# A change to a kernel

A Trainium2 kernel in raw Bass. Each change is traced through the code before it is run; then its result is given, and at the end why.

## The inputs

From the reference program:

~~~python
kernel_name = 'mk_perceiver_d2_seqx_r8_b15bf7'
~~~

The reference program's inputs, by name, type and shape:

~~~text
x: float32 [1, 64, 128]
ctx_1024: float32 [1, 6272, 128]
L0_xattn_Wq: float32 [128, 128]
L0_xattn_bq: float32 [128]
L0_xattn_Wk: float32 [128, 128]
L0_xattn_bk: float32 [128]
L0_xattn_Wv: float32 [128, 128]
L0_xattn_bv: float32 [128]
L0_xattn_Wo: float32 [128, 128]
L0_xattn_bo: float32 [128]
L0_attn_Wq: float32 [16, 64, 128]
L0_attn_bq: float32 [16, 64]
L0_attn_Wk: float32 [16, 64, 128]
L0_attn_bk: float32 [16, 64]
L0_attn_Wv: float32 [16, 64, 128]
L0_attn_bv: float32 [16, 64]
L0_attn_proj: float32 [1024, 128]
L0_ffn_router_w: float32 [128, 8]
L0_ffn_w1: float32 [8, 128, 128]
L0_ffn_w2: float32 [8, 128, 128]
L0_ffn_shared_gate_up: float32 [128, 256]
L0_ffn_shared_down: float32 [128, 128]
L0_ffn_shared_gate_w: float32 [128, 1]
L1_xattn_Wq: float32 [128, 128]
L1_xattn_bq: float32 [128]
L1_xattn_Wk: float32 [128, 128]
L1_xattn_bk: float32 [128]
L1_xattn_Wv: float32 [128, 128]
L1_xattn_bv: float32 [128]
L1_xattn_Wp: float32 [128, 128]
L1_xattn_bp: float32 [128]
L1_xattn_q_gamma: float32 [8]
L1_xattn_q_beta: float32 [8]
L1_xattn_k_gamma: float32 [8]
L1_xattn_k_beta: float32 [8]
L1_attn_qkv_w: float32 [384, 128]
L1_attn_qkv_b: float32 [384]
L1_attn_proj_w: float32 [128, 128]
L1_attn_proj_b: float32 [128]
L1_ffn_gate_w: float32 [128, 32]
L1_ffn_shared_gate_w: float32 [128, 256]
L1_ffn_shared_up_w: float32 [128, 256]
L1_ffn_shared_down_w: float32 [256, 128]
L1_ffn_routed_gate_w: float32 [32, 128, 256]
L1_ffn_routed_up_w: float32 [32, 128, 256]
L1_ffn_routed_down_w: float32 [32, 256, 128]
~~~

## The kernel

This version passes the check below. Parts that the changes do not touch are left out, as marked.

~~~python
from contextlib import ExitStack
import numpy as np
import concourse.bass as bass
from concourse import mybir
F32 = mybir.dt.float32
F32R = mybir.dt.float32r
U32 = mybir.dt.uint32
ALU = mybir.AluOpType
ACT = mybir.ActivationFunctionType
AX = mybir.AxisListType.X
P = 128
T = 64
D = 128
S = 6272
H = 16
DH = D // H
NG = 4
HG = H // NG
GC = HG * DH
GQ = HG * T
NT = S // P
BT = 4
NB = -(-NT // BT)
CW = BT * P
AUG = DH + 1
SH = 16
SD = 64
NP_ = SH // 2
E0, E1 = 8, 32
F0, F1 = 128, 256
EW = 3 * F1
EPS = 1e-5
XSCALE = DH ** -0.5
HR = 64
HC = GC // 2
LO_Q, SHIFT, LO_K = HC, 2 * HC, 3 * HC
KC = [(0, 2), (2, 4), (4, 7), (7, 10), (10, NB)]
CTX_PIECES = [0, 512, 1536, 3072, 4608, S]
MAXN = 2 * NB
KEYS_AHEAD = 6
STEPS_OF_GROUP = [[0]] + [[b, b + 1] for b in range(1, NB, 2)]
MAX_BANKS = (4, 5, 7)
PROBS = 3
# ... lines 44 to 51 left out
SLOTS = slot_list()
EARLY_SLOTS = 3
# ... lines 54 to 66 left out
STEP_SLOTS = slots_of_steps()
READS_OF_LAYER = NB + len(SLOTS)
def slots_before(l):
    return l * READS_OF_LAYER + NB
STEPS = 2 * (NB + 1)
DONE = {"out": 4, "ln1": 6, "qk": 10, "v": 14, "probs": 16, "z": 16, "ln2": 18, "ffn": 24, "h": STEPS, "ln3": STEPS}
ACT_DONE = {"ln1": 4, "v": 10, "exp": 10, "ln2": 16, "ffn": 18, "ln3": STEPS}
HI_DONE = {"scores": 3, "z": 5, "h": 9, "y": 11}
def v_schedule(c):
    done = [0, 0, 1, 1, 2, 2] + [2 + min(6, -(-2 * n // 3)) + max(0, 3 * (n - 8) // 4) for n in range(NB)] + [NB]
    at = c + KEYS_AHEAD
    return range(done[at - 1] if at else 0, done[at] if c + 1 < NB else NB)
def v_bank(l, c):
    return 2 + c % 2 if l == 0 else c % 4
def width(c):
    return min(CW, S - c * CW)
def tiles(i):
    return min(BT, NT - i * BT)
HE_CHUNKS = [(0, 2), (2, 8), (8, 16), (16, 24), (24, E1)]
FIRST = [("wk0", P, D), ("bk0", P, 1)]
EARLY = [("wv0", P, D), ("wq0x3", P, NG * P), ("bq0x3", P, NG), ("wo0", P, D)]
LATE = [("wqa", P, SH * SD), ("wka", P, SH * SD), ("wva", P, SH * SD), ("proja", P, NP_ * D),
        ("bqa", P, NP_), ("bka", P, NP_), ("bva", P, SH),
        ("w1", P, (E0 + 2) * F0), ("w2", P, E0 * D), ("sdown0", P, D), ("router0", P, E0 + 1)]
CONST = [("ident", P, P), ("avg", P, P), ("sel", P, 2 * AUG), ("fold", P, T), ("hmask", P, HG // 2), ("lowrow", P, 1), ("avgq", P, P),
         ("headmask", P, H), ("causal", P, T), ("iota", P, E1), ("cos", T, DH), ("sin", T, DH),
         ("qgb", P, 2), ("kgb", P, 2), ("x", T, D)]
ROWS = [("bv0", T, D), ("bo0", T, D), ("bv1", T, D), ("bp1", T, D), ("bproj1", T, D), ("bqkv1", T, 3 * D)]
SMALL1 = [("wv1", P, D), ("wp1", P, D), ("wproj1", P, D), ("gate1", P, E1)]
RAW1 = [("wk1", P, D), ("wq1", P, D), ("cen", P, P), ("cenq", P, P), ("cen3", P, NG * P), ("bk1", P, 1), ("bq1x3", P, NG)]
TAIL1 = [("wqkv1", P, 3 * D), ("sgu1", P, 2 * F1), ("sdown1", P, 2 * D)]
PACKS = {"first": FIRST, "early": EARLY, "late": LATE, "const": CONST, "rows": ROWS, "small1": SMALL1, "raw1": RAW1, "tail1": TAIL1}
def words(pack):
    return sum(w for _, _, w in PACKS[pack])
NEAR = (3 * S - words("tail1")) // EW
assert (E1 - NEAR) * EW <= words("first") + words("early") + words("late")
def perceiver(nc, ctxT, packs, experts, out):
    with ExitStack() as ctx:
        def sb(name, shape, dt=F32):
            return ctx.enter_context(nc.sbuf_tensor(name, shape, dt))
        def sem(name):
            return ctx.enter_context(nc.semaphore(name))
        ps = ctx.enter_context(nc.psum_tensor("ps", [P, 8, 512], F32))
        arena = sb("arena", [P, 3 * S])
        ctx_sb, khi, klo = arena[:, 0:S], arena[:, S:2 * S], arena[:, 2 * S:3 * S]
        kst = sb("kst", [P, 2, S], F32R)
        qst = sb("qst", [P, NG, P], F32R)
        vaug = sb("vaug", [P, NT, H, AUG])
        prob = sb("prob", [P, PROBS, 2, BT * P])
        w0 = sb("w0", [P, words("first") + words("early") + words("late")])
        consts = sb("consts", [P, words("const")])
        rows = sb("rows", [T, words("rows")])
        small1 = sb("small1", [P, words("small1")])
        wk1c = sb("wk1c", [P, D])
        wq1c = sb("wq1c", [P, NG * P])
        bk1c = sb("bk1c", [P, 1])
        bk1g = sb("bk1g", [P, 1])
        bq1c = sb("bq1c", [P, NG])
        y = sb("y", [T, D])
        yT2 = sb("yT2", [P, 2 * T])
        attT = sb("attT", [P, T])
        avsb = sb("avsb", [P, GQ])
        eps_col = sb("eps_col", [P, 1])
        mx = sb("mx", [P, 2, NB])
        mneg = sb("mneg", [P, 2])
# ... lines 132 to 138 left out
        view = {}
# ... lines 140 to 143 left out
        for pack, items in PACKS.items():
            t, at = base[pack]
            for name, r, w in items:
                view[name] = t[0:r, at:at + w]
                at += w
        ident = view["ident"]
        yT = yT2[:, 0:T]
        x = view["x"]
        flat = prob.rearrange("p a s b -> p (a s b)")
        scratch = flat[:, 2048:3072]
        q_a, q_b = scratch[:, 0:256], scratch[:, 256:512]
        sa_q, sa_k, sa_s = flat[:, 0:1024], flat[:, 1024:1536], flat[:, 1536:2048]
        sa_pT, sa_v = flat[:, 0:1024], scratch[:, 0:1024]
        s1_qk, s1_r = scratch[0:T, 0:2 * D], scratch[0:T, 2 * D:6 * D]
        s1_v = sa_k[0:T, 0:H * AUG].rearrange("p (h a) -> p h a", a=AUG)
        SL = (E0 + 2) // 2
        f0_sig, f0_h, f0_hT = (flat[:, k * SL * F0:(k + 1) * SL * F0] for k in range(3))
        vflat = vaug.rearrange("p t h a -> p (t h a)")
        f1_mask, f1_x, f1_h1 = (vflat[:, k * E1 * T:(k + 1) * E1 * T].rearrange("p (e q) -> p e q", e=E1) for k in range(3))
# ... lines 163 to 165 left out
        def expert(e):
            return arena[:, e * EW:(e + 1) * EW] if e < NEAR else w0[:, (e - NEAR) * EW:(e - NEAR + 1) * EW]
        in_pack = {n: sem("in_" + n) for n in PACKS}
# ... lines 169 to 173 left out
        ones_set = sem("ones_set")
# ... lines 175 to 183 left out
        q_ready = sem("q_ready")
# ... lines 185 to 202 left out
        def nth(tag):
            return int(tag[2:]) + 1
        def ev(name):
            if name not in once:
                once[name] = sem(name)
            return once[name]
        block = ctx.enter_context(nc.Block())
        def stack_half(queue, l, g, k, p):
            G = NG * l + g
            b0, b1 = KC[k]
            a, b = b0 * CW, min(b1 * CW, S)
            queue.wait_ge(k_split, l * NB + min(b1, NB))
            queue.wait_ge(ones_set, G % 2 + 1)
            if G >= 2:
                queue.wait_ge(scores_done, NB * (G - 2) + b1)
            for r, src in ((0, khi), (LO_Q, khi), (LO_K, klo)):
                to = HR * p + r
                queue.dma_start(kst[to:to + HC, G % 2, a:b].bitcast(F32),
                                src[g * GC + HC * p:g * GC + HC * (p + 1), a:b]).then_inc(in_stack[G % 2][k][p], 16)
        @block.sync
        def _(sp):
            def load(pack):
                t, at = base[pack]
                rmax = max(r for _, r, _ in PACKS[pack])
                sp.dma_start(t[0:rmax, at:at + words(pack)], packs[pack][0:rmax, :]).then_inc(in_pack[pack], 16)
            def stack(l, g, k):
                stack_half(sp, l, g, k, 0)
            def load_experts(i, e0, e1):
                t, at = (arena, e0 * EW) if e0 < NEAR else (w0, (e0 - NEAR) * EW)
                sp.dma_start(t[:, at:at + (e1 - e0) * EW], experts[:, e0 * EW:e1 * EW]).then_inc(in_exp[i], 16)
            def ctx_piece(i):
                a, b = CTX_PIECES[i], CTX_PIECES[i + 1]
                sp.dma_start(ctx_sb[:, a:b], ctxT[:, a:b]).then_inc(in_ctx[i], 16)
            load("first")
            for i in range(len(in_ctx)):
                ctx_piece(i)
                if i == 0:
                    load("early")
            ahead = 2
            for k in range(len(KC) + ahead):
                if k < len(KC):
                    stack(0, 0, k)
                if k >= ahead:
                    stack(0, 1, k - ahead)
            load("raw1")
            load("rows")
            load("small1")
            for g in (2, 3):
                for k in range(len(KC)):
                    stack(0, g, k)
            sp.wait_ge(ev("l1_weights"), 1)
            load("late")
            for g in range(2):
                for k in range(len(KC)):
                    stack(1, g, k)
            sp.wait_ge(ev("ffn0_y"), 1)
            load_experts(1, NEAR, E1)
            sp.wait_ge(v_set, 2 * NB)
            first = S // EW
            load_experts(0, 0, first)
            for g in (2, 3):
                for k in range(len(KC)):
                    stack(1, g, k)
            for s in range(2):
                for k in range(len(KC)):
                    for p in range(2):
                        sp.wait_ge(in_stack[s][k][p], 48 * 4)
            load("tail1")
            load_experts(2, first, NEAR)
            sp.wait_ge(ev("out_ready"), 1)
            sp.dma_start(out, x).then_inc(out_stored, 16)
            sp.wait_ge(out_stored, 16)
        @block.gpsimd
        def _(pool):
            def stack(l, g, k):
                stack_half(pool, l, g, k, 1)
            for s in range(2):
                nc.gpsimd.memset(kst[:, s, :].bitcast(F32), 1.0).then_inc(ones_set, 1)
                pool.wait_ge(ones_set, s + 1)
            nc.gpsimd.memset(vaug[:, :, :, DH], 1.0).then_inc(v_ones, 1)
            pool.wait_ge(v_ones, 1)
            ahead = 2
            for k in range(len(KC) + ahead):
                if k < len(KC):
                    stack(0, 0, k)
                if k >= ahead:
                    stack(0, 1, k - ahead)
            for g in (2, 3):
                for k in range(len(KC)):
                    stack(0, g, k)
            pool.wait_ge(av_done, NG * NB)
            nc.gpsimd.memset(flat[:, 0:1024], 0.0).then_inc(ev("qbd_zero"), 1)
            pool.wait_ge(ev("qbd_zero"), 1)
            for c in range(NB):
                a, b = c * CW, c * CW + width(c)
                pool.wait_ge(k_rstd, c + 1)
                nc.gpsimd.tensor_tensor(klo[:, a:b], klo[:, a:b], khi[:, a:b], ALU.mult).then_inc(k_scaled, 1)
                for k, (_, b1) in enumerate(KC):
                    if c == min(b1 + 2, NB - 1):
                        stack(1, 0, k)
            for g in range(1, NG):
                for k in range(len(KC)):
                    stack(1, g, k)
        @block.scalar
        def _(act):
            n = [0]
            def link(ins):
                n[0] += 1
                ins.then_inc(act_step, 1)
                act.wait_ge(act_step, n[0])
            act.dma_start(consts[:, :], packs["const"]).then_inc(in_pack["const"], 16)
            nc.scalar.preload_act_table_set("natural_log_exp_and_others")
            def v_out(l, c):
                k = tiles(c)
                act.wait_ge(v_proj, l * NB + c + 1)
                nc.scalar.activation(vaug[:, BT * c:BT * c + k, :, 0:DH],
                                     ps[:, v_bank(l, c), 0:k * D].rearrange("p (t h d) -> p t h d", t=k, h=H),
                                     ACT.Copy).then_inc(v_set, 1)
            def keys0(c):
                a, b = c * CW, c * CW + width(c)
                act.wait_ge(k_proj, c + 1)
                nc.scalar.activation(khi[:, a:b].bitcast(F32R), ps[:, c % 2, 0:width(c)], ACT.Identity,
                                     bias=view["bk0"]).then_inc(k_full, 1)
# ... lines 326 to 343 left out
            def exps(l):
                for g in range(NG):
                    for i in range(NB):
                        B = (NG * l + g) * NB + i
# ... lines 348 to 354 left out
            def norm_std(tag):
                act.wait_ge(ln_var, nth(tag))
                link(nc.scalar.activation(lnv[:, 0:1], mv[:, 1:2], ACT.Ln, bias=eps_col[0:T, 0:1]))
                nc.scalar.activation(rstd[:, 0:1], lnv[:, 0:1], ACT.Exp, scale=-0.5).then_inc(ln_std, 1)
            act.wait_ge(ev("eps_set"), 1)
            norm_std("ln0")
            act.wait_ge(in_pack["first"], 16)
            for c in range(-KEYS_AHEAD, NB):
                if c + KEYS_AHEAD < NB:
# ... lines 364 to 366 left out
            exps(0)
            act.wait_ge(ev("l1_weights"), 1)
            for s in range(2):
                for k in range(len(KC)):
# ... lines 371 to 395 left out
            for c in range(3):
                v_out(1, c)
            act.wait_ge(ev("q1_var"), 1)
            link(nc.scalar.activation(q_b, ps[:, 6, 256:256 + NG * T], ACT.Ln, bias=eps_col[:, 0:1]))
            nc.scalar.activation(q_b, q_b, ACT.Exp, scale=-0.5).then_inc(ev("q1_std"), 1)
            for c in range(3, NB):
                v_out(1, c)
# ... lines 403 to 418 left out
        def _(dve):
            n = [0]
            def link(ins):
                n[0] += 1
                ins.then_inc(dve_step, 1)
                dve.wait_ge(dve_step, n[0])
            V = nc.vector
            def norm(tag, copies=1):
                link(V.bn_stats(st6[:, :], x))
                V.bn_aggr(mv[:, :], st6[:, :]).then_inc(ln_var, 1)
                dve.wait_ge(ln_var, nth(tag))
                dve.wait_ge(ln_std, nth(tag))
                V.tensor_scalar(y[:, :], x, mv[:, 0:1], rstd[:, 0:1], ALU.subtract, ALU.mult).then_inc(ln_y, 1)
                dve.wait_ge(ln_ps, nth(tag))
                V.tensor_copy(yT2[:, 0:copies * T].rearrange("p (c t) -> p c t", t=T),
                              ps[:, 7, 0:T].unsqueeze(1).to_broadcast([P, copies, T])).then_inc(ln_yT, 1)
            def stack_queries():
                link(V.tensor_copy(q_b.bitcast(F32R), q_a))
                link(V.scalar_tensor_tensor(q_a, q_b, view["lowrow"], q_a, ALU.mult, ALU.add))
                qv = q_a.rearrange("p (g q) -> p g q", g=NG)
                for h in range(HG // 2):
                    last = V.tensor_scalar(qst[:, :, h * T:(h + 1) * T], qv, view["hmask"][:, h:h + 1], None, ALU.mult)
                last.then_inc(q_ready, 1)
            def max_slot(l, s):
                kind, g, m = SLOTS[s]
                bnk = MAX_BANKS[s % 3]
                dve.wait_ge(max_made, slots_before(l) + s + 1)
                if kind == "shift":
                    for p in range(2):
                        r = HR * p + SHIFT
                        last = V.tensor_copy(qst[r:r + 2, g, :], ps[r:r + 2, bnk, p * P:(p + 1) * P])
                    last.then_inc(shift_ready, 1)
                    dve.wait_ge(shift_ready, NG * l + g + 1)
                    dve.sem_inc(max_read, 1)
                    return
                k, p = m // 2, m % 2
                V.reduce_max(mx[:, p, k:k + 1], ps[:, bnk, 0:width(k)], AX).then_inc(max_read, 1)
                if m == MAXN - 1:
                    shift(slots_before(l) + s + 1)
            def max_pair(l, k):
                dve.wait_ge(max_made, l * READS_OF_LAYER + k + 1)
                b0 = 4 + 2 * (k % 2)
                V.tensor_reduce(mx[:, :, k], ps[:, b0:b0 + 2, 0:width(k)], AX, ALU.max).then_inc(max_read, 1)
            def shift(reads):
                dve.wait_ge(max_read, reads)
                link(V.tensor_reduce(mneg[:, :], mx[:, :, :], AX, ALU.max))
                link(V.tensor_scalar(mneg[:, :], mneg[:, :], -1.0, None, ALU.mult))
                link(V.tensor_copy(mhl[:, :, 0].bitcast(F32R), mneg[:, :]))
                V.tensor_tensor(mhl[:, :, 1].bitcast(F32R), mneg[:, :], mhl[:, :, 0], ALU.subtract).then_inc(shift_cols, 1)
            def copy_acc(G):
                dve.wait_ge(av_done, NB * (G + 1))
                if G >= 1:
                    dve.wait_ge(o_ready, G)
                V.tensor_copy(avsb[:, :], ps[:, 6, 0:GQ]).then_inc(acc_copied, 1)
            key_step = [0]
            def keys_until(n):
                for c in range(key_step[0], min(n, NB)):
                    a, b = c * CW, c * CW + width(c)
                    dve.wait_ge(k_scaled, c + 1)
                    V.tensor_scalar(khi[:, a:b].bitcast(F32R), klo[:, a:b], view["kgb"][:, 1:2], None,
                                    ALU.add).then_inc(k_full, 1)
                    dve.wait_ge(k_full, NB + c + 1)
                    V.scalar_tensor_tensor(klo[:, a:b], klo[:, a:b], view["kgb"][:, 1:2], khi[:, a:b],
                                           ALU.add, ALU.subtract).then_inc(k_split, 1)
                    key_step[0] = c + 1
            def split(c):
                a, b = c * CW, c * CW + width(c)
                dve.wait_ge(k_full, c + 1)
                V.scalar_tensor_tensor(klo[:, a:b], ps[:, c % 2, 0:width(c)], view["bk0"], khi[:, a:b],
                                       ALU.add, ALU.subtract).then_inc(k_split, 1)
            def cross(l):
                G0 = NG * l
                for k in range(NB):
                    if l == 0 and k + KEYS_AHEAD < NB:
                        split(k + KEYS_AHEAD)
                    max_pair(l, k)
                shift(slots_before(l))
                for s in range(EARLY_SLOTS):
                    max_slot(l, s)
                for n, slots in enumerate(STEP_SLOTS):
                    g, j = divmod(n, len(STEPS_OF_GROUP))
                    for s in slots:
                        max_slot(l, s)
                    if j == 0 and g >= 1:
                        copy_acc(G0 + g - 1)
                    if l == 0 and g == NG - 1 and j == 1:
                        dve.wait_ge(ev("l1_wkps"), 1)
                        V.tensor_copy(wk1c[:, :], ps[:, 7, 0:D])
                        V.tensor_copy(bk1c[:, :], ps[:, 7, D:D + 1])
                        V.tensor_tensor(bk1g[:, :], ps[:, 7, D:D + 1], view["kgb"][:, 0:1], ALU.mult)
                        V.tensor_copy(bq1c[:, :], ps[:, 7, D + 1:D + 1 + NG]).then_inc(ev("l1_wk"), 1)
                        dve.wait_ge(ev("l1_wqps"), 1)
                        V.tensor_copy(wq1c[:, :], ps[:, 5, :]).then_inc(ev("l1_weights"), 1)
                copy_acc(G0 + NG - 1)
            def cross_out(l, bv, bo, tag):
                dve.wait_ge(o_ready, NG * (l + 1))
                o = ps[0:T, 6, GQ:GQ + H * AUG].rearrange("p (h a) -> p h a", a=AUG)
                link(V.reciprocal(stat[0:T, 0:H], o[:, :, DH]))
                att = y[:, :].rearrange("p (h a) -> p h a", a=DH)
                link(V.tensor_tensor(att, o[:, :, 0:DH], stat[0:T, 0:H].unsqueeze(2).to_broadcast([T, H, DH]), ALU.mult))
                V.tensor_tensor(y[:, :], y[:, :], bv, ALU.add).then_inc(ev(f"{tag}_att"), 1)
                link(V.tensor_tensor(x, x, bo, ALU.add))
                dve.wait_ge(ev(f"{tag}_attps"), 1)
                V.tensor_copy(attT[:, :], ps[:, 6, 0:T]).then_inc(ev(f"{tag}_attT"), 1)
                dve.wait_ge(ev(f"{tag}_proj"), 1)
                link(V.tensor_tensor(x, ps[0:T, 6, 128:256], x, ALU.add))
# ... lines 525 to 531 left out
            def turned(tag, half):
                dve.wait_ge(ev(f"{tag}_pT"), half + 1)
                V.tensor_copy(sa_pT[0:T, half * 512:(half + 1) * 512], ps[0:T, 4 + half, :]).then_inc(ev(f"{tag}_pTs"), 1)
            V.memset(eps_col[:, :], EPS).then_inc(ev("eps_set"), 1)
            V.memset(ps[:, 6, :], 0.0).then_inc(zeroed, 1)
            dve.wait_ge(in_pack["const"], 16)
            norm("ln0")
            dve.wait_ge(in_pack["first"], 16)
            split(0)
            dve.wait_ge(in_pack["early"], 16)
            dve.wait_ge(ev("q0_ps"), 1)
            link(V.tensor_tensor(q_a.rearrange("p (g q) -> p g q", g=NG),
                                 ps[:, 6, 256:256 + NG * T].rearrange("p (g q) -> p g q", g=NG),
                                 view["bq0x3"].unsqueeze(2).to_broadcast([P, NG, T]), ALU.add))
            stack_queries()
            for c in range(1, KEYS_AHEAD):
                split(c)
            cross(0)
            dve.wait_ge(in_pack["rows"], 16)
            cross_out(0, view["bv0"], view["bo0"], "x0")
            norm("ln1")
# ... lines 553 to 559 left out
            V.tensor_tensor(sa_k[:].rearrange("p (j q) -> p j q", q=T), ps[:, 5, :].rearrange("p (j q) -> p j q", q=T),
                            view["bka"].unsqueeze(2).to_broadcast([P, NP_, T]), ALU.add).then_inc(ev("sa0_qk"), 1)
            keys_until(HI_DONE["scores"])
            shifted_scores("sa0")
# ... lines 564 to 573 left out
            V.tensor_tensor(sa_k[:].rearrange("p (h q) -> p h q", h=SH), ps[:, 6, :].rearrange("p (h q) -> p h q", h=SH),
                            view["bva"].unsqueeze(2).to_broadcast([P, SH, T // 2]), ALU.add).then_inc(ev("sa0_zT"), 1)
            dve.wait_ge(ev("sa0_proj"), 1)
            link(V.scalar_tensor_tensor(x, ps[0:T, 7, 0:D], SD ** -0.5, x, ALU.mult, ALU.add))
# ... lines 578 to 581 left out
            link(V.max(stat[:, 24:32], lg))
            V.tensor_scalar(stat[:, 8:9], stat[:, 24:25], -1.0, None, ALU.mult).then_inc(ev("ffn0_negmax"), 1)
            link(V.max_index(idx8[:, :], stat[:, 24:32], lg))
            link(V.tensor_copy(stat[:, 32:34], idx8[:, 0:2]))
# ... lines 586 to 616 left out
            norm("ln3")
            dve.wait_ge(ev("q1_ps"), 1)
            qa3 = q_a.rearrange("p (g q) -> p g q", g=NG)
            link(V.tensor_tensor(qa3, ps[:, 6, 0:NG * T].rearrange("p (g q) -> p g q", g=NG),
                                 bq1c[:, :].unsqueeze(2).to_broadcast([P, NG, T]), ALU.add))
            V.tensor_tensor(q_b, q_a, q_a, ALU.mult).then_inc(ev("q1_sq"), 1)
            keys_until(NB)
            dve.wait_ge(ev("q1_std"), 1)
            link(V.tensor_tensor(q_a, q_a, q_b, ALU.mult))
            link(V.tensor_scalar(q_a, q_a, view["qgb"][:, 0:1], view["qgb"][:, 1:2],
                                 ALU.mult, ALU.add))
            stack_queries()
            cross(1)
            cross_out(1, view["bv1"], view["bp1"], "x1")
            norm("ln4")
            dve.wait_ge(ev("sa1_qkps"), 1)
            link(V.tensor_tensor(s1_qk, ps[0:T, 4, 0:2 * D], view["bqkv1"][:, 0:2 * D], ALU.add))
            qk = s1_qk.rearrange("p (h a) -> p h a", a=DH)
            r1 = s1_r[:, 0:2 * D].rearrange("p (h a) -> p h a", a=DH)
# ... lines 636 to 640 left out
            link(V.tensor_tensor(r2[:, :, half:DH], qk[:, :, 0:half],
                                 view["sin"][:, half:DH].unsqueeze(1).to_broadcast([T, 2 * H, half]), ALU.mult))
            V.tensor_tensor(s1_r[:, 0:2 * D], s1_r[:, 0:2 * D], s1_r[:, 2 * D:4 * D], ALU.add).then_inc(ev("sa1_rope"), 1)
            link(V.tensor_tensor(x, x, view["bproj1"], ALU.add))
            dve.wait_ge(ev("sa1_qkT"), 1)
# ... lines 646 to 653 left out
            V.tensor_tensor(s1_v[:, :, 0:DH], ps[0:T, 5, 0:D].rearrange("p (h a) -> p h a", a=DH),
                            view["bqkv1"][:, 2 * D:3 * D].rearrange("p (h a) -> p h a", a=DH),
                            ALU.add).then_inc(ev("sa1_vs"), 1)
            shifted_scores("sa1")
            turned("sa1", 0)
# ... lines 659 to 684 left out
            link(V.tensor_scalar(stat[0:T, 10:11], stat[0:T, 8:9], 0.5, 0.5, ALU.mult, ALU.add))
            V.tensor_scalar(stat[0:T, 11:12], stat[0:T, 10:11], 0.5, None, ALU.mult).then_inc(ev("top1_score"), 1)
            link(V.tensor_tensor(stat[0:T, 12:13], stat[0:T, 10:11], stat[0:T, 10:11], ALU.mult))
            dve.wait_ge(ev("shared_tanh"), 1)
# ... lines 689 to 692 left out
            EC = 8
# ... lines 694 to 715 left out
            dve.wait_ge(ev("ffn1_out"), 1)
            V.tensor_tensor(x, ps[0:T, 4, 0:D], x, ALU.add).then_inc(ev("out_ready"), 1)
        @block.tensor
        def _(pe):
            mm = nc.tensor.matmul
            def one(out_, lhsT, rhs, start=True, stop=True):
                return mm(out_, lhsT, rhs, start=start, stop=stop, skip_group_check=True)
            key_step = [0]
# ... lines 724 to 731 left out
            def keep_busy(n):
                for _ in range(n):
                    one(ps[:, 0, 0:2 * P], ident, view["sel"][:, 0:1].to_broadcast([P, 2 * P]))
            def yT_of(tag):
                pe.wait_ge(ln_y, nth(tag))
                nc.tensor.transpose(ps[:, 7, 0:T], y[:, :], ident[0:T, 0:T]).then_inc(ln_ps, 1)
                pe.wait_ge(ln_yT, nth(tag))
            def key_chunk(l, c, w):
# ... lines 740 to 747 left out
            def var_chunk(c):
                a, b = c * CW, c * CW + width(c)
                pe.wait_ge(k_sq, c + 1)
                if c >= 2:
                    pe.wait_ge(k_rstd, c - 1)
                one(ps[:, 2 + c % 2, 0:width(c)], view["avg"], khi[:, a:b]).then_inc(k_var, 1)
            def v_chunk(l, c, w):
                ring = 2 if l == 0 else 4
                if c >= ring:
                    pe.wait_ge(v_set, l * NB + c + 1 - ring)
                for t in range(tiles(c)):
                    a = (BT * c + t) * P
                    last = one(ps[:, v_bank(l, c), t * D:(t + 1) * D], ctx_sb[:, a:a + P], w)
                last.then_inc(v_proj, 1)
            def stack_there(G, k):
                for j, (b0, b1) in enumerate(KC):
                    if b0 == k:
                        for p in range(2):
                            pe.wait_ge(in_stack[G % 2][j][p], 48 * (G // 2 + 1))
            def max_scores(G, k, p, bnk):
                a, b = k * CW, k * CW + width(k)
                r = slice(HR * p, HR * (p + 1))
                return one(ps[:, bnk, 0:width(k)], qst[r, G % NG, :], kst[r, G % 2, a:b])
            def max_slot(l, s):
                kind, g, m = SLOTS[s]
                bnk = MAX_BANKS[s % 3]
                if kind == "shift":
                    pe.wait_ge(shift_cols, NG * l + g + 1)
                elif m % 2 == 0:
                    stack_there(NG * l + g, m // 2)
                pe.wait_ge(max_read, slots_before(l) + max(0, s - 2))
                if kind == "shift":
                    for p in range(2):
                        r = HR * p + SHIFT
                        last = one(ps[r:r + 2, bnk, p * P:(p + 1) * P], mhl[:, p, :], ident)
                    last.then_inc(max_made, 1)
                else:
                    max_scores(NG * l + g, m // 2, m % 2, bnk).then_inc(max_made, 1)
# ... lines 786 to 792 left out
            def scores(G, i):
                B = NB * G + i
# ... lines 795 to 804 left out
            def weighted(G, i):
                B = NB * G + i
                g = G % NG
                pe.wait_ge(exp_done, B + 1)
                if i == 0 and G >= 1:
                    pe.wait_ge(acc_copied, G)
                for p in range(2):
                    for t in range(tiles(i)):
                        h = HG * g + 2 * p
                        last = one(ps[32 * t:32 * t + 2 * AUG, 6, p * P:(p + 1) * P],
                                   vaug[:, BT * i + t, h:h + 2, :].rearrange("p h a -> p (h a)"),
                                   prob[:, B % PROBS, p, t * P:(t + 1) * P],
                                   start=(i == 0 and p == 0), stop=(i == NB - 1))
                last.then_inc(av_done, 1)
# ... lines 819 to 826 left out
            def cross(l):
                G0 = NG * l
                for s in range(EARLY_SLOTS):
                    max_slot(l, s)
                before = []
                for n, slots in enumerate(STEP_SLOTS):
                    g, j = divmod(n, len(STEPS_OF_GROUP))
                    here = [(G0 + g, i) for i in STEPS_OF_GROUP[j]]
                    left = list(slots)
                    for G, i in here:
                        scores(G, i)
                        upto = 2 if left and SLOTS[left[0]][0] == "max" else 3
                        for s in left[:upto]:
                            max_slot(l, s)
                        left = left[upto:]
                    for G, i in before:
                        weighted(G, i)
                    for s in left:
                        max_slot(l, s)
                    if j == 1 and g >= 1:
                        gather(G0 + g - 1)
                    if l == 0 and g == NG - 1 and j == 1:
                        pe.wait_ge(in_pack["raw1"], 16)
                        pe.wait_ge(max_read, READS_OF_LAYER)
                        one(ps[:, 7, 0:D], view["wk1"], view["cen"])
                        one(ps[:, 7, D:D + 1], view["cen"], view["bk1"])
                        one(ps[:, 7, D + 1:D + 1 + NG], view["cenq"], view["bq1x3"]).then_inc(ev("l1_wkps"), 1)
                        one(ps[:, 5, :], view["wq1"], view["cen3"]).then_inc(ev("l1_wqps"), 1)
                    before = here
                for G, i in before:
                    weighted(G, i)
                gather(G0 + NG - 1)
            def cross_out(w, tag):
                pe.wait_ge(ev(f"{tag}_att"), 1)
                nc.tensor.transpose(ps[:, 6, 0:T], y[:, :], ident[0:T, 0:T]).then_inc(ev(f"{tag}_attps"), 1)
                pe.wait_ge(ev(f"{tag}_attT"), 1)
                one(ps[0:T, 6, 128:256], attT[:, :], w).then_inc(ev(f"{tag}_proj"), 1)
            def causal_mask():
                one(ps[:, 6, :], ident, view["causal"].unsqueeze(1).to_broadcast([P, 8, T]), stop=False)
            def turn_probs(tag, ready, steps=0, busy=0):
# ... lines 867 to 873 left out
                pe.wait_ge(ev(f"{tag}_pTs"), 2)
            pe.wait_ge(in_pack["first"], 16)
            key_chunk(0, 0, view["wk0"])
            pe.wait_ge(in_pack["const"], 16)
            yT_of("ln0")
            pe.wait_ge(in_pack["early"], 16)
            pe.wait_ge(zeroed, 1)
            for g in range(NG):
                last = one(ps[:, 6, 256 + g * T:256 + (g + 1) * T], view["wq0x3"][:, g * P:(g + 1) * P], yT[:, :])
            last.then_inc(ev("q0_ps"), 1)
            for c in range(-KEYS_AHEAD, NB):
                if 0 < c + KEYS_AHEAD < NB:
                    key_chunk(0, c + KEYS_AHEAD, view["wk0"])
                if c == 0:
                    pe.wait_ge(q_ready, 1)
                if c >= 0:
                    max_pair(0, c)
# ... lines 891 to 893 left out
            pe.wait_ge(v_ones, 1)
            pe.wait_ge(ones_set, 2)
            cross(0)
            keys_until(DONE["out"])
            cross_out(view["wo0"], "x0")
            keys_until(DONE["ln1"])
            yT_of("ln1")
            pe.wait_ge(in_pack["late"], 16)
            for w, bnk in (("wqa", 4), ("wka", 5)):
                for h in range(SH):
# ... lines 904 to 953 left out
            keys_until(STEPS)
            pe.wait_ge(in_pack["small1"], 16)
            pe.wait_ge(k_sq, NB)
            v_chunk(1, 0, view["wv1"])
            v_chunk(1, 1, view["wv1"])
            yT_of("ln3")
            for g in range(NG):
                last = one(ps[:, 6, g * T:(g + 1) * T], wq1c[:, g * P:(g + 1) * P], yT[:, :])
            last.then_inc(ev("q1_ps"), 1)
            pe.wait_ge(k_rstd, NB)
            v_chunk(1, 2, view["wv1"])
            pe.wait_ge(ev("q1_sq"), 1)
            one(ps[:, 6, 256:256 + NG * T], view["avgq"], q_b).then_inc(ev("q1_var"), 1)
            v_chunk(1, 3, view["wv1"])
            pe.wait_ge(q_ready, 2)
            for c in range(NB):
                max_pair(NG, c)
                for v in range(4 + (NB - 4) * c // NB, 4 + (NB - 4) * (c + 1) // NB):
                    v_chunk(1, v, view["wv1"])
# ... lines 973 to 977 left out
            yT_of("ln4")
            pe.wait_ge(in_pack["tail1"], 16)
            one(ps[0:T, 4, 0:2 * D], yT[:, :], view["wqkv1"][:, 0:2 * D]).then_inc(ev("sa1_qkps"), 1)
            one(ps[0:T, 5, 0:D], yT[:, :], view["wqkv1"][:, 2 * D:3 * D]).then_inc(ev("sa1_vps"), 1)
            causal_mask()
            keep_busy(2)
# ... lines 984 to 1002 left out
            pe.wait_ge(ev("sa1_o"), 1)
            nc.tensor.transpose(ps[:, 6, 0:T], y[:, :], ident[0:T, 0:T]).then_inc(ev("sa1_oT"), 1)
            pe.wait_ge(ev("sa1_oTs"), 1)
            one(ps[0:T, 6, 128:256], attT[:, :], view["wproj1"]).then_inc(ev("sa1_proj"), 1)
            keep_busy(3)
            yT_of("ln5")
            one(ps[0:T, 6, 0:E1], yT[:, :], view["gate1"]).then_inc(ev("ffn1_logits"), 1)
            keep_busy(2)
            pe.wait_ge(ev("top1_index"), 1)
            one(ps[:, 7, 0:T], stat[0:T, 9:10].to_broadcast([T, P]), ident[0:T, 0:T]).then_inc(ev("index_row"), 1)
            for hh in range(2):
                last = one(ps[64 * hh:64 * hh + 64, 5, 0:F1], yT[:, :], view["sgu1"][:, hh * F1:(hh + 1) * F1])
# ... lines 1015 to 1035 left out
            for e in range(E1):
# ... lines 1037 to 1039 left out
                for k in range(2):
                    last = one(ps[64 * k:64 * k + 64, 5, 0:D], f1_he[k][:, e, :],
                               expert(e)[:, 2 * F1 + k * D:2 * F1 + (k + 1) * D], start=False, stop=(e == E1 - 1))
            last.then_inc(ev("ffn1_d"), 1)
            pe.wait_ge(ev("ffn1_ds"), 1)
            one(ps[0:T, 4, 0:D], view["fold"], y2).then_inc(ev("ffn1_out"), 1)
def _stacked(w):
    out = np.zeros((w.shape[0], NG, 2, HR), w.dtype)
    for r in (0, LO_Q, LO_K):
        out[:, :, :, r:r + HC] = w.reshape(w.shape[0], NG, 2, HC)
    return out.reshape(w.shape[0], NG * P)
def _constants():
    c = {}
    head = np.arange(P) // DH
    same = (head[:, None] == head[None, :]).astype(np.float32) / DH
    cen = np.eye(P, dtype=np.float32) - same
    c["ident"] = np.eye(P, dtype=np.float32)
    c["avg"] = same
    c["cen"] = cen
    c["cen3"] = _stacked(cen)
    row = np.arange(P) % HR
    piece = row // HC
    head_q = np.where(piece == SHIFT // HC, -1 - np.arange(P), np.arange(P) // HC * 2 + row % HC // DH)
    c["avgq"] = (head_q[:, None] == head_q[None, :]).astype(np.float32) / DH
    c["cenq"] = np.eye(P, dtype=np.float32) - c["avgq"]
    r = np.arange(P) % 32
    c["sel"] = (r[:, None] == np.arange(2 * AUG)[None, :]).astype(np.float32)
    c["fold"] = (np.arange(P)[:, None] % T == np.arange(T)[None, :]).astype(np.float32)
    head_row = row % HC // DH
    heads = np.arange(HG // 2)
    c["hmask"] = ((head_row[:, None] == heads[None, :]) & (piece != SHIFT // HC)[:, None]).astype(np.float32)
    c["lowrow"] = -(piece == LO_Q // HC).astype(np.float32)[:, None]
    c["headmask"] = (head[:, None] == np.arange(H)[None, :]).astype(np.float32)
    q, k = np.arange(P)[:, None] % T, np.arange(T)[None, :]
    c["causal"] = np.where(k > q, np.float32(-1e30), np.float32(0)).astype(np.float32)
    c["iota"] = np.tile(np.arange(E1, dtype=np.float32), (P, 1))
    half = DH // 2
    freqs = np.float32(1.0) / np.float32(10000.0) ** (np.arange(half, dtype=np.float32) / np.float32(half))
    angle = np.arange(T, dtype=np.float32)[:, None] * freqs[None, :].astype(np.float32)
    cos, sin = np.cos(angle).astype(np.float32), np.sin(angle).astype(np.float32)
    c["cos"] = np.concatenate([cos, cos], axis=1)
    c["sin"] = np.concatenate([-sin, sin], axis=1)
    return c
def _blocks(w, n):
    return w.reshape(n, P, -1).transpose(1, 0, 2).reshape(P, -1)
def _layout(i):
    a = dict(_constants())
    rep = lambda v: np.broadcast_to(v[None, :], (T, v.shape[0]))
    b3 = lambda b: _stacked(b[None, :]).reshape(NG, P).T
    a["wk0"], a["wv0"], a["wo0"] = i["L0_xattn_Wk"], i["L0_xattn_Wv"], i["L0_xattn_Wo"]
    a["wq0x3"], a["bq0x3"] = _stacked(i["L0_xattn_Wq"]), b3(i["L0_xattn_bq"])
    a["bk0"] = i["L0_xattn_bk"].reshape(P, 1)
    for n, m in (("wqa", "Wq"), ("wka", "Wk"), ("wva", "Wv")):
        a[n] = i["L0_attn_" + m].reshape(SH * SD, D).T
    for n, m in (("bqa", "bq"), ("bka", "bk")):
        a[n] = i["L0_attn_" + m].reshape(NP_, P).T
    a["bva"] = np.tile(i["L0_attn_bv"].T, (2, 1))
    a["proja"] = _blocks(i["L0_attn_proj"], NP_)
    a["w1"] = np.concatenate([i["L0_ffn_w1"].transpose(1, 0, 2).reshape(P, -1), i["L0_ffn_shared_gate_up"]], axis=1)
    a["w2"] = i["L0_ffn_w2"].transpose(1, 0, 2).reshape(P, -1)
    a["sdown0"] = i["L0_ffn_shared_down"]
    a["router0"] = np.concatenate([i["L0_ffn_router_w"], i["L0_ffn_shared_gate_w"]], axis=1)
    a["x"] = i["x"][0]
    for n, m in (("bv0", "L0_xattn_bv"), ("bo0", "L0_xattn_bo"), ("bv1", "L1_xattn_bv"), ("bp1", "L1_xattn_bp"),
                 ("bproj1", "L1_attn_proj_b"), ("bqkv1", "L1_attn_qkv_b")):
        a[n] = rep(i[m])
    a["wv1"], a["wp1"] = i["L1_xattn_Wv"].T, i["L1_xattn_Wp"].T
    a["wk1"], a["wq1"] = i["L1_xattn_Wk"], i["L1_xattn_Wq"]
    a["bk1"], a["bq1x3"] = i["L1_xattn_bk"].reshape(P, 1), b3(i["L1_xattn_bq"])
    a["qgb"] = np.concatenate([_stacked(np.tile(i["L1_xattn_q_" + n], H)[None, :])[0, 0:P, None] for n in ("gamma", "beta")], axis=1)
    a["kgb"] = np.stack([np.tile(i["L1_xattn_k_gamma"], H), np.tile(i["L1_xattn_k_beta"], H)], axis=1)
    a["wproj1"], a["wqkv1"] = i["L1_attn_proj_w"].T, i["L1_attn_qkv_w"].T
    a["gate1"] = i["L1_ffn_gate_w"]
    a["sgu1"] = np.concatenate([i["L1_ffn_shared_gate_w"], i["L1_ffn_shared_up_w"]], axis=1)
    a["sdown1"] = _blocks(i["L1_ffn_shared_down_w"], 2)
    packs = {}
    for pack, items in PACKS.items():
        out = np.zeros((P, words(pack)), np.float32)
        at = 0
        for name, r, w in items:
            out[0:r, at:at + w] = a[name]
            at += w
        packs[pack] = out
    gate = i["L1_ffn_routed_gate_w"].transpose(1, 0, 2)
    up = i["L1_ffn_routed_up_w"].transpose(1, 0, 2)
    down = i["L1_ffn_routed_down_w"].reshape(E1, 2, P, D).transpose(2, 0, 1, 3).reshape(P, E1, 2 * D)
    experts = np.concatenate([gate, up, down], axis=2).reshape(P, E1 * EW)
    return np.ascontiguousarray(i["ctx_1024"][0].T), packs, np.ascontiguousarray(experts)
def kernel(**inputs):
# ... lines 1129 to 1134 left out
    aps = {n: nc.dram_tensor(n, a.shape, mybir.dt.from_np(a.dtype), kind="ExternalInput").ap() for n, a in arrays.items()}
    out = nc.dram_tensor("out", (T, D), F32, kind="ExternalOutput").ap()
# ... lines 1137 to 1140 left out
~~~

## The check

Each version is built for the chip and then run in the instruction-level simulator with its race detector on. The run must end, and the outputs must be finite and agree with the reference within bounds. A version can fail by a data race, a semaphore race, a deadlock, NaN or inf, wrong values, a read of memory that it has not written, or a refusal by the build. The simulator fills memory that was never written with NaN and refuses most reads of bytes that still belong to an earlier tile.

## Change 1, to the kernel above

~~~diff
--- before.py
+++ after.py
@@ -8,6 +8,7 @@
 ALU = mybir.AluOpType
 ACT = mybir.ActivationFunctionType
 AX = mybir.AxisListType.X
+AX2 = mybir.AxisListType.XY
 P = 128
 T = 64
 D = 128
@@ -31,6 +32,8 @@
 EW = 3 * F1
 EPS = 1e-5
 XSCALE = DH ** -0.5
+QROWS = P
+XR = 3 * GC
 HR = 64
 HC = GC // 2
 LO_Q, SHIFT, LO_K = HC, 2 * HC, 3 * HC
@@ -84,16 +87,16 @@
     return min(BT, NT - i * BT)
 HE_CHUNKS = [(0, 2), (2, 8), (8, 16), (16, 24), (24, E1)]
 FIRST = [("wk0", P, D), ("bk0", P, 1)]
-EARLY = [("wv0", P, D), ("wq0x3", P, NG * P), ("bq0x3", P, NG), ("wo0", P, D)]
+EARLY = [("wv0", P, D), ("wq0x3", P, NG * XR), ("bq0x3", XR, NG), ("wo0", P, D)]
 LATE = [("wqa", P, SH * SD), ("wka", P, SH * SD), ("wva", P, SH * SD), ("proja", P, NP_ * D),
         ("bqa", P, NP_), ("bka", P, NP_), ("bva", P, SH),
         ("w1", P, (E0 + 2) * F0), ("w2", P, E0 * D), ("sdown0", P, D), ("router0", P, E0 + 1)]
-CONST = [("ident", P, P), ("avg", P, P), ("sel", P, 2 * AUG), ("fold", P, T), ("hmask", P, HG // 2), ("lowrow", P, 1), ("avgq", P, P),
+CONST = [("ident", P, P), ("avg", P, P), ("sel", P, 2 * AUG), ("fold", P, T),
          ("headmask", P, H), ("causal", P, T), ("iota", P, E1), ("cos", T, DH), ("sin", T, DH),
-         ("qgb", P, 2), ("kgb", P, 2), ("x", T, D)]
+         ("qgb", QROWS, 2), ("kgb", P, 2), ("x", T, D)]
 ROWS = [("bv0", T, D), ("bo0", T, D), ("bv1", T, D), ("bp1", T, D), ("bproj1", T, D), ("bqkv1", T, 3 * D)]
 SMALL1 = [("wv1", P, D), ("wp1", P, D), ("wproj1", P, D), ("gate1", P, E1)]
-RAW1 = [("wk1", P, D), ("wq1", P, D), ("cen", P, P), ("cenq", P, P), ("cen3", P, NG * P), ("bk1", P, 1), ("bq1x3", P, NG)]
+RAW1 = [("wk1", P, D), ("wq1", P, D), ("cen", P, P), ("cen3", P, NG * XR), ("bk1", P, 1), ("bq1x3", XR, NG)]
 TAIL1 = [("wqkv1", P, 3 * D), ("sgu1", P, 2 * F1), ("sdown1", P, 2 * D)]
 PACKS = {"first": FIRST, "early": EARLY, "late": LATE, "const": CONST, "rows": ROWS, "small1": SMALL1, "raw1": RAW1, "tail1": TAIL1}
 def words(pack):
@@ -117,8 +120,10 @@
         consts = sb("consts", [P, words("const")])
         rows = sb("rows", [T, words("rows")])
         small1 = sb("small1", [P, words("small1")])
+        hmask = sb("hmask", [P, HG // 2])
+        lowrow = sb("lowrow", [P, 1])
         wk1c = sb("wk1c", [P, D])
-        wq1c = sb("wq1c", [P, NG * P])
+        rowsof = sb("rowsof", [P, P])
         bk1c = sb("bk1c", [P, 1])
         bk1g = sb("bk1g", [P, 1])
         bq1c = sb("bq1c", [P, NG])
@@ -151,6 +156,7 @@
         x = view["x"]
         flat = prob.rearrange("p a s b -> p (a s b)")
         scratch = flat[:, 2048:3072]
+        wq0s, wq1s = flat[:, 0:NG * P], w0[:, 0:NG * P]
         q_a, q_b = scratch[:, 0:256], scratch[:, 256:512]
         sa_q, sa_k, sa_s = flat[:, 0:1024], flat[:, 1024:1536], flat[:, 1536:2048]
         sa_pT, sa_v = flat[:, 0:1024], scratch[:, 0:1024]
@@ -207,6 +213,12 @@
                 once[name] = sem(name)
             return once[name]
         block = ctx.enter_context(nc.Block())
+        def spread(copy, to, w, n):
+            tv = to[:, 0:n * P].rearrange("k (g s j c) -> k g s j c", g=n, s=2, c=HC)
+            wv = w[:, 0:n * XR].rearrange("k (g u c) -> k g u c", g=n, c=HC)
+            for p in range(2):
+                last = copy(tv[:, :, p], wv[:, :, p].unsqueeze(2).to_broadcast([P, n, HR // HC, HC]))
+            return last
         def stack_half(queue, l, g, k, p):
             G = NG * l + g
             b0, b1 = KC[k]
@@ -256,6 +268,7 @@
                 for k in range(len(KC)):
                     stack(1, g, k)
             sp.wait_ge(ev("ffn0_y"), 1)
+            sp.wait_ge(ev("q1_ps"), 1)
             load_experts(1, NEAR, E1)
             sp.wait_ge(v_set, 2 * NB)
             first = S // EW
@@ -276,9 +289,13 @@
         def _(pool):
             def stack(l, g, k):
                 stack_half(pool, l, g, k, 1)
-            for s in range(2):
-                nc.gpsimd.memset(kst[:, s, :].bitcast(F32), 1.0).then_inc(ones_set, 1)
-                pool.wait_ge(ones_set, s + 1)
+            nc.gpsimd.memset(kst[:, 0, :].bitcast(F32), 1.0).then_inc(ones_set, 1)
+            pool.wait_ge(in_pack["const"], 16)
+            spread(nc.gpsimd.tensor_copy, rowsof, ident, 1).then_inc(ev("spread0"), 1)
+            pool.wait_ge(in_pack["early"], 16)
+            spread(nc.gpsimd.tensor_copy, wq0s, view["wq0x3"], NG).then_inc(ev("wq0_spread"), 1)
+            nc.gpsimd.memset(kst[:, 1, :].bitcast(F32), 1.0).then_inc(ones_set, 1)
+            pool.wait_ge(ones_set, 2)
             nc.gpsimd.memset(vaug[:, :, :, DH], 1.0).then_inc(v_ones, 1)
             pool.wait_ge(v_ones, 1)
             ahead = 2
@@ -287,6 +304,9 @@
                     stack(0, 0, k)
                 if k >= ahead:
                     stack(0, 1, k - ahead)
+            pool.wait_ge(in_pack["raw1"], 16)
+            pool.wait_ge(q_ready, 1)
+            spread(nc.gpsimd.tensor_copy, rowsof, view["cen"], 1).then_inc(ev("spread1"), 1)
             for g in (2, 3):
                 for k in range(len(KC)):
                     stack(0, g, k)
@@ -432,12 +452,19 @@
                 dve.wait_ge(ln_ps, nth(tag))
                 V.tensor_copy(yT2[:, 0:copies * T].rearrange("p (c t) -> p c t", t=T),
                               ps[:, 7, 0:T].unsqueeze(1).to_broadcast([P, copies, T])).then_inc(ln_yT, 1)
-            def stack_queries():
-                link(V.tensor_copy(q_b.bitcast(F32R), q_a))
-                link(V.scalar_tensor_tensor(q_a, q_b, view["lowrow"], q_a, ALU.mult, ALU.add))
+            def row_masks():
+                V.tensor_reduce(lowrow[:, 0:1], ident.rearrange("p (s r) -> p s r", s=2)[:, :, LO_Q:LO_Q + HC], AX2, ALU.add, negate=True)
+                heads = ident.rearrange("p (r h d) -> p r h d", h=2, d=DH)
+                for h in range(HG // 2):
+                    V.tensor_reduce(hmask[:, h:h + 1], heads[:, :, h, :], AX2, ALU.add)
+                for p in range(2):
+                    V.memset(hmask[HR * p + SHIFT:HR * p + SHIFT + HC, :], 0.0)
+            def stack_queries(q):
+                link(V.tensor_copy(q_b.bitcast(F32R), q))
+                link(V.scalar_tensor_tensor(q_a, q_b, lowrow[:, 0:1], q, ALU.mult, ALU.add))
                 qv = q_a.rearrange("p (g q) -> p g q", g=NG)
                 for h in range(HG // 2):
-                    last = V.tensor_scalar(qst[:, :, h * T:(h + 1) * T], qv, view["hmask"][:, h:h + 1], None, ALU.mult)
+                    last = V.tensor_scalar(qst[:, :, h * T:(h + 1) * T], qv, hmask[:, h:h + 1], None, ALU.mult)
                 last.then_inc(q_ready, 1)
             def max_slot(l, s):
                 kind, g, m = SLOTS[s]
@@ -508,7 +535,7 @@
                         V.tensor_tensor(bk1g[:, :], ps[:, 7, D:D + 1], view["kgb"][:, 0:1], ALU.mult)
                         V.tensor_copy(bq1c[:, :], ps[:, 7, D + 1:D + 1 + NG]).then_inc(ev("l1_wk"), 1)
                         dve.wait_ge(ev("l1_wqps"), 1)
-                        V.tensor_copy(wq1c[:, :], ps[:, 5, :]).then_inc(ev("l1_weights"), 1)
+                        spread(V.tensor_copy, wq1s, ps[:, 5, :], NG).then_inc(ev("l1_weights"), 1)
                 copy_acc(G0 + NG - 1)
             def cross_out(l, bv, bo, tag):
                 dve.wait_ge(o_ready, NG * (l + 1))
@@ -536,14 +563,12 @@
             V.memset(ps[:, 6, :], 0.0).then_inc(zeroed, 1)
             dve.wait_ge(in_pack["const"], 16)
             norm("ln0")
+            row_masks()
             dve.wait_ge(in_pack["first"], 16)
             split(0)
             dve.wait_ge(in_pack["early"], 16)
             dve.wait_ge(ev("q0_ps"), 1)
-            link(V.tensor_tensor(q_a.rearrange("p (g q) -> p g q", g=NG),
-                                 ps[:, 6, 256:256 + NG * T].rearrange("p (g q) -> p g q", g=NG),
-                                 view["bq0x3"].unsqueeze(2).to_broadcast([P, NG, T]), ALU.add))
-            stack_queries()
+            stack_queries(ps[:, 6, 256:256 + NG * T])
             for c in range(1, KEYS_AHEAD):
                 split(c)
             cross(0)
@@ -625,7 +650,7 @@
             link(V.tensor_tensor(q_a, q_a, q_b, ALU.mult))
             link(V.tensor_scalar(q_a, q_a, view["qgb"][:, 0:1], view["qgb"][:, 1:2],
                                  ALU.mult, ALU.add))
-            stack_queries()
+            stack_queries(q_a)
             cross(1)
             cross_out(1, view["bv1"], view["bp1"], "x1")
             norm("ln4")
@@ -850,8 +875,10 @@
                         pe.wait_ge(max_read, READS_OF_LAYER)
                         one(ps[:, 7, 0:D], view["wk1"], view["cen"])
                         one(ps[:, 7, D:D + 1], view["cen"], view["bk1"])
-                        one(ps[:, 7, D + 1:D + 1 + NG], view["cenq"], view["bq1x3"]).then_inc(ev("l1_wkps"), 1)
-                        one(ps[:, 5, :], view["wq1"], view["cen3"]).then_inc(ev("l1_wqps"), 1)
+                        pe.wait_ge(ev("spread1"), 1)
+                        one(ps[:, 7, D + 1:D + 1 + NG], rowsof[0:XR, :],
+                            view["bq1x3"]).then_inc(ev("l1_wkps"), 1)
+                        one(ps[:, 5, 0:NG * XR], view["wq1"], view["cen3"]).then_inc(ev("l1_wqps"), 1)
                     before = here
                 for G, i in before:
                     weighted(G, i)
@@ -878,8 +905,11 @@
             yT_of("ln0")
             pe.wait_ge(in_pack["early"], 16)
             pe.wait_ge(zeroed, 1)
+            pe.wait_ge(ev("spread0"), 1)
+            one(ps[:, 6, 256:256 + NG * T], rowsof[0:XR, :], view["bq0x3"].unsqueeze(2).to_broadcast([XR, NG, T]), stop=False)
+            pe.wait_ge(ev("wq0_spread"), 1)
             for g in range(NG):
-                last = one(ps[:, 6, 256 + g * T:256 + (g + 1) * T], view["wq0x3"][:, g * P:(g + 1) * P], yT[:, :])
+                last = one(ps[:, 6, 256 + g * T:256 + (g + 1) * T], wq0s[:, g * P:(g + 1) * P], yT[:, :], start=False, stop=(g == NG - 1))
             last.then_inc(ev("q0_ps"), 1)
             for c in range(-KEYS_AHEAD, NB):
                 if 0 < c + KEYS_AHEAD < NB:
@@ -958,12 +988,12 @@
             v_chunk(1, 1, view["wv1"])
             yT_of("ln3")
             for g in range(NG):
-                last = one(ps[:, 6, g * T:(g + 1) * T], wq1c[:, g * P:(g + 1) * P], yT[:, :])
+                last = one(ps[:, 6, g * T:(g + 1) * T], wq1s[:, g * P:(g + 1) * P], yT[:, :])
             last.then_inc(ev("q1_ps"), 1)
             pe.wait_ge(k_rstd, NB)
             v_chunk(1, 2, view["wv1"])
             pe.wait_ge(ev("q1_sq"), 1)
-            one(ps[:, 6, 256:256 + NG * T], view["avgq"], q_b).then_inc(ev("q1_var"), 1)
+            one(ps[:, 6, 256:256 + NG * T], view["avg"], q_b).then_inc(ev("q1_var"), 1)
             v_chunk(1, 3, view["wv1"])
             pe.wait_ge(q_ready, 2)
             for c in range(NB):
@@ -1043,11 +1073,6 @@
             last.then_inc(ev("ffn1_d"), 1)
             pe.wait_ge(ev("ffn1_ds"), 1)
             one(ps[0:T, 4, 0:D], view["fold"], y2).then_inc(ev("ffn1_out"), 1)
-def _stacked(w):
-    out = np.zeros((w.shape[0], NG, 2, HR), w.dtype)
-    for r in (0, LO_Q, LO_K):
-        out[:, :, :, r:r + HC] = w.reshape(w.shape[0], NG, 2, HC)
-    return out.reshape(w.shape[0], NG * P)
 def _constants():
     c = {}
     head = np.arange(P) // DH
@@ -1056,19 +1081,11 @@
     c["ident"] = np.eye(P, dtype=np.float32)
     c["avg"] = same
     c["cen"] = cen
-    c["cen3"] = _stacked(cen)
-    row = np.arange(P) % HR
-    piece = row // HC
-    head_q = np.where(piece == SHIFT // HC, -1 - np.arange(P), np.arange(P) // HC * 2 + row % HC // DH)
-    c["avgq"] = (head_q[:, None] == head_q[None, :]).astype(np.float32) / DH
-    c["cenq"] = np.eye(P, dtype=np.float32) - c["avgq"]
+    c["cen3"] = np.concatenate([np.tile(cen[:, g * GC:(g + 1) * GC], (1, 3)) for g in range(NG)], axis=1)
     r = np.arange(P) % 32
     c["sel"] = (r[:, None] == np.arange(2 * AUG)[None, :]).astype(np.float32)
     c["fold"] = (np.arange(P)[:, None] % T == np.arange(T)[None, :]).astype(np.float32)
-    head_row = row % HC // DH
-    heads = np.arange(HG // 2)
-    c["hmask"] = ((head_row[:, None] == heads[None, :]) & (piece != SHIFT // HC)[:, None]).astype(np.float32)
-    c["lowrow"] = -(piece == LO_Q // HC).astype(np.float32)[:, None]
+    c["hmask"] = ((np.arange(QROWS)[:, None] % GC) // DH == np.arange(HG)[None, :]).astype(np.float32)
     c["headmask"] = (head[:, None] == np.arange(H)[None, :]).astype(np.float32)
     q, k = np.arange(P)[:, None] % T, np.arange(T)[None, :]
     c["causal"] = np.where(k > q, np.float32(-1e30), np.float32(0)).astype(np.float32)
@@ -1085,9 +1102,10 @@
 def _layout(i):
     a = dict(_constants())
     rep = lambda v: np.broadcast_to(v[None, :], (T, v.shape[0]))
-    b3 = lambda b: _stacked(b[None, :]).reshape(NG, P).T
+    g3 = lambda w: np.concatenate([np.tile(w[:, g * GC:(g + 1) * GC], (1, 3)) for g in range(NG)], axis=1)
+    b3 = lambda b: np.tile(b.reshape(NG, GC).T, (3, 1))
     a["wk0"], a["wv0"], a["wo0"] = i["L0_xattn_Wk"], i["L0_xattn_Wv"], i["L0_xattn_Wo"]
-    a["wq0x3"], a["bq0x3"] = _stacked(i["L0_xattn_Wq"]), b3(i["L0_xattn_bq"])
+    a["wq0x3"], a["bq0x3"] = g3(i["L0_xattn_Wq"]), b3(i["L0_xattn_bq"])
     a["bk0"] = i["L0_xattn_bk"].reshape(P, 1)
     for n, m in (("wqa", "Wq"), ("wka", "Wk"), ("wva", "Wv")):
         a[n] = i["L0_attn_" + m].reshape(SH * SD, D).T
@@ -1106,7 +1124,8 @@
     a["wv1"], a["wp1"] = i["L1_xattn_Wv"].T, i["L1_xattn_Wp"].T
     a["wk1"], a["wq1"] = i["L1_xattn_Wk"], i["L1_xattn_Wq"]
     a["bk1"], a["bq1x3"] = i["L1_xattn_bk"].reshape(P, 1), b3(i["L1_xattn_bq"])
-    a["qgb"] = np.concatenate([_stacked(np.tile(i["L1_xattn_q_" + n], H)[None, :])[0, 0:P, None] for n in ("gamma", "beta")], axis=1)
+    gb = np.stack([np.tile(i["L1_xattn_q_gamma"], H), np.tile(i["L1_xattn_q_beta"], H)], axis=1)
+    a["qgb"] = gb[:QROWS]
     a["kgb"] = np.stack([np.tile(i["L1_xattn_k_gamma"], H), np.tile(i["L1_xattn_k_beta"], H)], axis=1)
     a["wproj1"], a["wqkv1"] = i["L1_attn_proj_w"].T, i["L1_attn_qkv_w"].T
     a["gate1"] = i["L1_ffn_gate_w"]
~~~

### Trace

1. Hunks in order.
 - Adds `AX2`, `QROWS = P`, `XR = 3 * GC` = 96.
 - Packs: `wq0x3` 512 to 384 columns, `bq0x3` and `bq1x3` to 96 rows, `cen3` to 384 columns; `hmask`, `lowrow`, `avgq`, `cenq` leave the packs.
 - Buffers: `hmask`, `lowrow`, `rowsof` are added, `wq1c` goes; `wq0s` is `flat[:, 0:512]`, `wq1s` is `w0[:, 0:512]`.
 - `spread` expands compact columns into the 2 x 4 x 16 row layout.
 - SP: an extra wait on `q1_ps` before experts enter `w0`.
 - Pool: the `kst` memsets are split around spreads into `rowsof` and `wq0s`; a second `rowsof` spread comes later.
 - DVE: `row_masks`, `stack_queries(q)`, spread out of PSUM bank 5.
 - PE: a bias matmul in bank 6, `rowsof` in bank 7, 384 columns in bank 5, `avg` for `avgq`.
 - Host: compact layouts.

2. Space in `w0`. first = 129, early = 128+384+4+128 = 644, late = 6569, total 7342 columns. `tail1` is 1152, so `NEAR` = (18816-1152)//768 = 23 and 9*768 = 6912 <= 7342. The assert holds. SBUF use shrinks: 512 columns of `wq1c` go, 128+2+1 come, and `w0` loses 128.

3. Does `spread` index rightly? With n=4, `to` has 512 = 4*2*j*16, so j=4 = `HR // HC`. The source has 384 = 4*6*16. For p, u=p picks columns 96g+16p to 96g+16p+15, which in the host's `g3` are channels 32g+16p onward. Each is copied to all four pieces of half p. The broadcast is `[P, 4, 4, 16]` on both sides, three free dims, SBUF to SBUF on Pool. With n=1, `rowsof[k, 64s+16j+c]` = ident[k, 16s+c]. Last trip p=1 carries the increment; p=0 is earlier on the same engine and both write disjoint bytes. The copies only read DMA data, and each Q7 core processes its own partitions in order, so no cross-core read of a Pool product occurs.

4. Layer 0 bias. `rowsof[0:XR, :]` against `bq0x3` `[96, 4, 64]` yields for row 64s+16j+c the entry k=16s+c, which is `bq[32g+16s+c]`; rows k of 32 to 95 meet zeros. The K extents are 96 on both operands and N is 256. The rows of `bq0x3` that are used are written by the host over all 96.

5. Accumulation in bank 6. The bias matmul has start=True, then four matmuls with `start=False` add into columns 256 to 511. The Trainium skill's PSUM page says the first clears bits over the bank and sets those of its columns, so each later one accumulates. All 128 partitions are written, so every quadrant is covered. `pe.wait_ge(zeroed, 1)` stands before, ordering the DVE memset. Closed.

6. Is `wq0s` safe in `prob`? Pool writes after `in_pack["early"]`, PE waits `wq0_spread`, and ACT's first probabilities need scores, which need `qst` and hence `q0_ps`. The wait lines inside `exps` and `scores` are left out; `weighted` waits on `exp_done` at least, and `qst` is built only after `q0_ps`. `q_a` and `q_b` begin at 2048, apart from 0:512.

7. Is `wq1s` overwritten or overwriting? It covers `wk0`, `bk0`, `wv0` and part of `wq0x3` (257:641). `wo0` sits at 645:773, untouched, which matters because `cross_out` reads it later. DVE writes after `l1_wqps`, itself after all layer-0 key and value projections on PE and after Pool's `wq0_spread`. `bk0` readers (ACT `keys0`, DVE `split`) finished before `l1_wqps`. SP's `late` follows `l1_weights`. Experts would overwrite columns 0:6912 of `w0`; the new `sp.wait_ge(ev("q1_ps"), 1)` orders that after the last read. The base table is left out, so where `raw1` lies is unseen; it is loaded with `wo0` still live and shrinks from 1029 to 773 columns.

8. Does the SP wait close a cycle? `q1_ps` needs `small1`, keys of layer 1 and `ln3`. `late`, `small1` and SP's layer-1 groups 0 and 1 are issued before the wait. Nothing printed on that path needs the experts or `tail1`. No cycle.

9. Pool's waits. `raw1` is issued by SP after `stack(0, 1, k)`, which needs `k_split`, `ones_set` and, for G<2, nothing of Pool's later groups. `q_ready` 1 needs `spread0` and `wq0_spread`, both issued earlier. The second spread overwrites `rowsof` after `q_ready`, which follows `q0_ps`, which follows the PE's bias matmul. PE waits `spread1` before reading. No cycle and no race.

10. `ones_set`: the wait between the two increments is gone. Can a wait for 1 be met by the second memset? Both increments come from Pool's in-order stream; `k_scaled` already steps with unwaited Pool increments and DVE waits at each value. The last `pool.wait_ge(ones_set, 2)` precedes the Pool DMAs.

11. Masks. `lowrow`: ident columns 64s+16 to 64s+31, summed and negated, give -1 exactly where p%64 is 16 to 31, the old `LO_Q` piece. `hmask[:, h]`: 1 where (p//8)%2 == h, then rows 32:48 and 96:112 are zeroed, the old `SHIFT` piece. The values match. The projection now fills SHIFT rows, but the mask zeroes them before `qst`, and the shift copy comes afterwards.

12. Order within `row_masks`. The reduce writes `hmask[:, h:h+1]` and the memset rewrites 16 of its rows, with no `link` between. Is that an unordered write pair? The VectorE page's held model says an instruction whose output starts in a different quadrant than the last output to that memory starts only after all earlier ones finish; the memset at 32 follows an output at quadrant 0, and that at 96 follows quadrant 1. So on the chip it is ordered. The later reads in `stack_queries` follow `link(V.tensor_copy(...))`, whose completion follows the masks on the FIFO; the code already lets one last increment cover several DVE writes (`qst`, `wk1c`). Whether the race detector demands a semaphore for the overwrite is not shown; this stays a residual risk.

13. `stack_queries(ps...)`: the copy reads PSUM, and the `scalar_tensor_tensor` has `q_b` in SBUF and one tensor in PSUM, within the one-PSUM-input rule. `lowrow` is a `[P, 1]` pointer. PE does not write bank 6 again before `q_ready`.

14. Layer 1. `cen` spread gives `cen[k, 16s+c]`; only k in the same 8-block below 32 is non-zero, so row sums use the first tile of `bq1x3`: the centred bias. `cen3` gives 384 columns of one bank, and the DVE spread reads only within 0:384. `avg` groups rows by eights, which equals `avgq` outside SHIFT rows. `gb` has period 8, as the stacked form did outside SHIFT rows. SHIFT rows stay finite because eps is added before Ln.

15. Weighing. No certain fault appears. The riskiest new access is the unlinked `hmask` overwrite of step 12, ordered by the quadrant hold and followed by `link(V.tensor_copy(q_b.bitcast(F32R), q))` before its read; the next is `wq1s` in `w0`, closed by the wait on `q1_ps`. If the detector objects to the overwrite, the failure would be a data race. The forecast is a pass.

Verdict before the run: it passes the check (chance of passing: 71 in 100).

### Result

The version failed with a data race.

~~~text
RaceCondition: Single-core race (core 0)
WRITE(hmask) without proper synchronization with prior op WRITE(hmask) which is DVE instruction #8, but this WRITE is only synchronized with DVE instructions through #5.
Prior Instruction I-1170 : DVE TensorReduce out=[dt.float32@hmask_set:[[2, 128], [1, 1]]] in=[dt.float32@consts_set:[[598, 128], [16, 8], [1, 8]]] op=AluOpType.add axis=AxisListType.XY 
Current Instruction I-1172 : DVE Memset out=[dt.float32@hmask_set+64:[[2, 16], [1, 2]]] mode=Const constant=0 
~~~

## Trying a fix

Step 12 found this overwrite but left it as a risk. I-1170, DVE #8, is the h=0 reduce; I-1172, the memset at `hmask_set+64` (partition 32), is synchronized through #5. A completion wait must separate both column reduces from the memsets.

~~~diff
--- before.py
+++ after.py
@@ -457,5 +457,5 @@
                 heads = ident.rearrange("p (r h d) -> p r h d", h=2, d=DH)
                 for h in range(HG // 2):
-                    V.tensor_reduce(hmask[:, h:h + 1], heads[:, :, h, :], AX2, ALU.add)
+                    link(V.tensor_reduce(hmask[:, h:h + 1], heads[:, :, h, :], AX2, ALU.add))
                 for p in range(2):
                     V.memset(hmask[HR * p + SHIFT:HR * p + SHIFT + HC, :], 0.0)
~~~

`link` increments `dve_step` and waits for its new count, so both column writes are complete before either memset. The two memsets touch disjoint rows, and `link(V.tensor_copy(q_b.bitcast(F32R), q))` stands before the first read of the masks. The counter is shared by all links, so no number elsewhere moves. What remains is a fault hidden behind this one: the unwaited first `ones_set` increment, or a left-out base of a pack that meets `wq1s`. Chance of passing: 82 in 100.

The patched version passed the check.

The pass confirms that completion waits before the memsets satisfy the detector, and it met neither risk in the forecast; the patched version was not run on a chip. For the check the patch cures the fault, with one wait more than needed: the one after `h=0`, since the `h=1` link covers both reduces. "no number elsewhere moves" is false: later `dve_step` counts rise by two, and `link` computes them.

## Why change 1 failed

The deciding rule comes from the message: two DVE writes of the same SBUF bytes need a completion wait or an explicit drain between them, and queue order does not replace it. Before the change `hmask` came ready-made in the `const` pack, and `dve.wait_ge(in_pack["const"], 16)` covered its readers. The Trainium skill's VectorE page would order the new pair on the chip by its quadrant hold, which it presents as a model; the check does not count that hold.

On a chip. Only the checker objects to this; by the code and the pages no harm to the result on a chip follows (not run).

The trace in hindsight. Step 12 found the exact pair, "with no `link` between", then settled on "So on the chip it is ordered" and left the detector as "a residual risk". The check is the simulator's race detector, so a quadrant hold on silicon could not close the question.

Its comparison with `qst` and `wk1c` is true but bears only on the later reads. Those writes, which share a last increment, touch disjoint bytes or different tensors; they show nothing about an overwrite. The printed code pointed the other way: dependent operations on the same bytes, such as the `mneg` reduce and its negation in `shift`, go through `link`.

Step 15 carried the error on by ranking the overwrite as ordered. The recounted figures of steps 2 and 7 (7342, 23, 645:773, 1029 to 773) hold.

To carry over. When a host-made constant becomes a fill followed by a partial overwrite on one engine, look for a completion wait between the two overlapping writes.
